# A change to a kernel

A Trainium2 kernel in raw Bass. Each change is traced through the code before it is run; then its result is given, and at the end why.

## The inputs

From the reference program:

~~~python
kernel_name = 'mk_decoder_postln_d1_seqx_r8_88a288'
~~~

The reference program's inputs, by name, type and shape:

~~~text
x: float32 [32, 64, 128]
ctx_1024: float32 [32, 64, 128]
mask_BxS2_fk1: float32 [32, 64]
L0_attn_W_aiv: float32 [128, 3072]
L0_attn_decay_bias: float32 [1024]
L0_attn_W_mix: float32 [1024, 128]
L0_attn_b_mix: float32 [128]
L0_xattn_Wp: float32 [128, 128]
L0_xattn_bp: float32 [128]
L0_ffn_routing_W: float32 [8, 128]
L0_ffn_expert_bias: float32 [8]
L0_ffn_sW1: float32 [128, 64]
L0_ffn_sb1: float32 [64]
L0_ffn_sW2: float32 [64, 128]
L0_ffn_sb2: float32 [128]
L0_ffn_rW1: float32 [8, 128, 64]
L0_ffn_rb1: float32 [8, 64]
L0_ffn_rW2: float32 [8, 64, 128]
L0_ffn_rb2: float32 [8, 128]
~~~

## The kernel

This version passes the check below. Parts that the changes do not touch are left out, as marked.

~~~python
import concourse.bass as bass
from concourse import mybir
from contextlib import ExitStack
def decoder_layer(nc, x, ctx_in, mask, w_aiv, decay_bias, w_mix, b_mix, wp, bp, routing_w,
                  expert_bias, s_w1, s_b1, s_w2, s_b2, r_w1, r_b1, r_w2, r_b2, out):
    F32, BF16, U32 = mybir.dt.float32, mybir.dt.bfloat16, mybir.dt.uint32
    ALU, ACT, AXX = mybir.AluOpType, mybir.ActivationFunctionType, mybir.AxisListType.X
    B, S, D = x.shape
    P = 128
    SEQ_T = P // S
    TILES = B * S // P
    TG = 4
    GROUPS = TILES // TG
    TOK = TG * P
    SEQ_G = TG * SEQ_T
    REC = w_mix.shape[0]
    CT = REC // P
    PAD = S + 1
    LEN = SEQ_G * PAD
    NH = 16
    DK = D // NH
    HH = NH // 2
    PAIRS = HH // 2
    UNITS = 2 * TG
    VC = DK + 1
    E, HID = r_b1.shape
    MT = E * HID // P
# ... lines 28 to 30 left out
    with ExitStack() as stack:
        def sb(name, shape, dt=F32):
            return stack.enter_context(nc.sbuf_tensor(name, shape, dt))
        def sem(name):
            return stack.enter_context(nc.semaphore(name))
# ... lines 36 to 39 left out
        wmix_sb = sb("wmix_sb", [P, CT, D])
        w1_sb = sb("w1_sb", [P, (E + 1) * HID])
# ... lines 42 to 44 left out
        wpT = sb("wpT", [P, D])
        rw_nat = sb("rw_nat", [E, D])
        rwT = sb("rwT", [P, E])
        NV = CT + MT + 1 + TILES
# ... lines 49 to 55 left out
        row_bias = sb("row_bias", [1, 2 * D + E])
        bias_bc = sb("bias_bc", [P, 2 * D + E])
        ones_row = sb("ones_row", [1, P])
        ident = sb("ident", [P, P])
        kmask = sb("kmask", [P, HH])
        sel = sb("sel", [E + 1, MT, P])
        ind = sb("ind", [SEQ_T, P], BF16)
# ... lines 63 to 67 left out
        a_buf = sb("a_buf", [P, CT, LEN])
        q_buf = sb("q_buf", [P, CT, LEN])
        h_buf = sb("h_buf", [P, CT, LEN])
        iv_buf = sb("iv_buf", [P, CT, TOK])
# ... lines 72 to 77 stand in the diff
        probT = [sb(f"probT{n}", [P, HH * S]) for n in range(2)]
        smax = sb("smax", [P, 2, HH])
        mask_q = sb("mask_q", [P, TG])
        rden = sb("rden", [P, 2, NH])
        rdenm = sb("rdenm", [P, 2, NH])
        attn = sb("attn", [P, TG, D])
        attnT = sb("attnT", [P, TOK])
        r2 = sb("r2", [P, TG, D])
        x2 = sb("x2", [P, TG, D])
        x2T = sb("x2T", [P, TOK])
        lg = sb("lg", [P, TG, E])
# ... lines 89 to 91 left out
        rt = [sb(f"rt{n}", [P, TG, E]) for n in range(12)]
        cf = sb("cf", [P, TG, E + 1])
        cfT = sb("cfT", [E + 1, TOK])
        hs = sb("hs", [P, MT + 1, TOK])
        hw = ctx_nat[:, :, :].rearrange("p (m t) d -> p m (t d)", m=MT)
        r3 = sb("r3", [P, TG, D])
        y_out = sb("y_out", [P, TG, D])
# ... lines 99 to 105 stand in the diff
        waiv_in = [sem(f"waiv_in{n}") for n in range(4)]
        small_in = sem("small_in")
        w_in = sem("w_in")
        out_done = sem("out_done")
# ... lines 110 to 114 left out
        prep_copied = sem("prep_copied")
        xb_made = sem("xb_made")
        za_ready, zi_ready, zv_ready = sem("za_ready"), sem("zi_ready"), sem("zv_ready")
# ... lines 118 to 124 stand in the diff
        dev_made = {n: sem(f"dev_made{n}") for n in (1, 2, 3)}
        rstd_made = {n: sem(f"rstd_made{n}") for n in (1, 2, 3)}
        xn_made = {n: sem(f"xn_made{n}") for n in (1, 2, 3)}
        x1T_ready, x1T_made = sem("x1T_ready"), sem("x1T_made")
        kexp_made, v2_made = sem("kexp_made"), sem("v2_made")
        score_ready, max_made, shifted = sem("score_ready"), sem("max_made"), sem("shifted")
# ... lines 131 to 133 left out
        attnT_ready, attnT_made, wp_ready = sem("attnT_ready"), sem("attnT_made"), sem("wp_ready")
        x2T_ready, x2T_made = sem("x2T_ready"), sem("x2T_made")
        lg_ready, lg_made = sem("lg_ready"), sem("lg_made")
        top_made, topi_made, topf_made = sem("top_made"), sem("topi_made"), sem("topf_made")
        nabs_made, expl_made, ln1p_made = sem("nabs_made"), sem("expl_made"), sem("ln1p_made")
        route_step = sem("route_step")
        sp_made, act_made, cf_made = sem("sp_made"), sem("act_made"), sem("cf_made")
        cfT_ready, cfT_made = sem("cfT_ready"), sem("cfT_made")
        cb_ready, hid_ready, silu_made, hw_made = sem("cb_ready"), sem("hid_ready"), sem("silu_made"), sem("hw_made")
        y_ready = sem("y_ready")
        w_in_act = sem("w_in_act")
        kb_made = sem("kb_made")
        pick_step = sem("pick_step")
        eps_col = sb("eps_col", [P, 1])
# ... lines 148 to 154 stand in the diff
        SMALL = 12
# ... lines 156 to 161 stand in the diff
        tile = lambda ap, t: ap[:, t * P:(t + 1) * P]
# ... lines 163 to 173 stand in the diff
            sp.sem_inc(out_done, 16)
            tok = lambda a: a.rearrange("(t b) s d -> (b s) t d", b=SEQ_T)
            w3 = w_aiv.rearrange("d (p c) -> d p c", p=3)
            sp.dma_start(x_nat[:, 0:TG, :], tok(x)[:, 0:TG, :]).then_inc(x_in[0], 16)
# ... lines 178 to 189 left out
            sp.dma_start(w1_sb[:, 0:E * HID].rearrange("d (e h) -> d e h", e=E),
                         r_w1.rearrange("e d h -> d e h")).then_inc(w_in, 16)
            sp.dma_start(w1_sb[:, E * HID:], s_w1).then_inc(w_in, 16)
            sp.dma_start(w2_sb[:, 0:MT, :], r_w2.rearrange("(m e) h d -> (e h) m d", e=2)).then_inc(w_in, 16)
            sp.dma_start(w2_sb[0:HID, MT, :], s_w2).then_inc(w_in, 16)
# ... lines 195 to 207 stand in the diff
            head_start(pool, v2_made)
            steps = [0]
            def step(ins):
                steps[0] += 1
                ins.then_inc(pool_step, 1)
                pool.wait_ge(pool_step, steps[0])
# ... lines 214 to 266 left out
        def _(pe):
            def prep(n):
# ... lines 269 to 277 left out
                elif name == "wp":
                    last = nc.tensor.transpose(to[:, 0:D], wp_nat[:, :], ident[:, :])
                elif name == "rw":
                    last = nc.tensor.transpose(to[:, 0:E], rw_nat[:, :], ident[0:E, 0:E])
                elif name == "bias":
                    pe.wait_ge(dve_const, 2)
                    last = nc.tensor.matmul(to[:, 0:2 * D + E], ones_row[:, :], row_bias[:, :], start=True, stop=True)
                else:
                    src, came = (x_nat, x_in) if name[0] == "x" else (ctx_nat, ctx_in_s)
                    g = int(name[1:])
                    pe.wait_ge(came[g], 16)
                    for t in range(TG):
# ... lines 290 to 334 stand in the diff
            def turn_probs(g, u):
                pe.wait_ge(exp_made, g * UNITS + u + 1)
                pe.wait_ge(pT_made, g * UNITS + u + 1)
                for p in range(PAIRS):
                    last = nc.tensor.transpose(tile(TR, p), tile(prob[u % 2], p), ident[:, :])
                last.then_inc(pT_ready, 1)
            def values(g, u):
                t, half = divmod(u, 2)
                pe.wait_ge(pT_made, g * UNITS + u + 1 + 1)
                if half == 0:
                    pe.wait_ge(v2_made, 2 * (g * TG + t + 1) + 1)
                    pe.wait_ge(attn_made, g * TG + t + 1)
                for p in range(PAIRS):
                    pair = half * PAIRS + p
                    for b in range(SEQ_T):
                        last = nc.tensor.matmul(PV[b * S:(b + 1) * S, pair * 2 * VC:(pair + 1) * 2 * VC],
                                                probT[u % 2][:, p * P + b * S:p * P + (b + 1) * S],
                                                v2[t][:, b, pair, :], start=True, stop=True)
                last.then_inc(pv_ready, 1)
            def turn(to, src):
                for t in range(TG):
                    last = nc.tensor.transpose(tile(to, t), src[:, t, :], ident[:, :])
                return last
            def turn_attn(g):
                pe.wait_ge(attn_made, g * TG + TG + 1)
                pe.wait_ge(pT_made, g * UNITS + UNITS + 1)
                turn(TR, attn).then_inc(attnT_ready, 1)
            def out_proj(g):
# ... lines 363 to 406 stand in the diff
                        if part == 0:
                            lhsT, rhs = tile(cfT, t), b2_sb[:, :]
                        elif part == 1:
# ... lines 410 to 498 stand in the diff
            row = lambda v: v.rearrange("(a n) -> a n", a=1)
            act.wait_ge(dve_const, 1)
            act.dma_start(vec_rows[0:CT, :], decay_bias.rearrange("(c p) -> c p", p=P)).then_inc(small_in, 16)
            act.dma_start(vec_rows[R_B1:R_B1 + MT, :], r_b1.rearrange("(m e) h -> m (e h)", e=2)).then_inc(small_in, 16)
            act.dma_start(vec_rows[R_B1 + MT:R_B1 + MT + 1, 0:HID], row(s_b1)).then_inc(small_in, 16)
            act.dma_start(vec_rows[R_MASK:NV, :], mask.rearrange("(t b) s -> t (b s)", b=SEQ_T)).then_inc(small_in, 16)
# ... lines 505 to 513 left out
            def prep_copy(n):
                name, src = PREP[n], prep_bank(n)
                dst = {"vec": vec[:, :], "mask": mask_key[:, :], "wp": wpT[:, :], "rw": rwT[:, :], "bias": bias_bc[:, :]}.get(name)
                if dst is None:
                    g = int(name[1:])
                    dst = xT[:, g * TOK:(g + 1) * TOK] if name[0] == "x" else flat(cT[:, g * TG:(g + 1) * TG, :])
# ... lines 520 to 537 stand in the diff
                act.wait_ge(a2_made, g * CT + ct + 1)
                nc.scalar.activation(seqs(q_buf, ct), seqs(q_buf, ct), ACT.Sqrt, bias=1.0, scale=-1.0).then_inc(s_made, 1)
            def exps(g, u):
                act.wait_ge(shifted, g * UNITS + u + 1)
                nc.scalar.activation(prob[u % 2][:, :], prob[u % 2][:, :], ACT.Exp).then_inc(exp_made, 1)
            def probs_turned(g, u):
                act.wait_ge(pT_ready, g * UNITS + u + 1 + 1)
                act.wait_ge(pv_ready, g * UNITS + max(0, u - 1) + 1)
                nc.scalar.activation(probT[u % 2][:, :], TR[:, :], ACT.Copy).then_inc(pT_made, 1)
            def deviation(n, g):
                act.wait_ge(mv_made[n], g * TG + TG)
# ... lines 549 to 620 stand in the diff
            nc.vector.memset(vec_rows[:, :], 0.0).then_inc(dve_const, 1)
            nc.vector.memset(ones_row[:, :], 1.0).then_inc(dve_const, 1)
            nc.vector.memset(eps_col[:, :], EPS).then_inc(dve_const, 1)
            nc.vector.memset(cf[:, :, E:], 1.0).then_inc(dve_const, 1)
            pads = lambda buf: buf.rearrange("p (s k) -> p s k", k=PAD)[:, :, 0]
# ... lines 626 to 636 left out
            def clamp_gate(g, ct):
                dve.wait_ge(a_made, g * CT + ct + 1)
                nc.vector.tensor_scalar(seqs(a_buf, ct), seqs(a_buf, ct), TINY, 1.0, ALU.max, ALU.min).then_inc(a_clamped, 1)
                dve.wait_ge(i_made, g * CT + ct + 1)
                dve.wait_ge(zv_ready, g * CT + ct + 1)
# ... lines 642 to 648 stand in the diff
            def scan_state(g, ct):
                at = g * CT + ct + 1
                dve.wait_ge(s_made, at)
                dve.wait_ge(iv_made, at)
                nc.vector.scalar_tensor_tensor(seqs(q_buf, ct), seqs(q_buf, ct), CLAMP, toks(iv_buf[:, ct, :]),
                                               ALU.max, ALU.mult).then_inc(sig_made, 1)
                dve.wait_ge(sig_made, at)
                dve.wait_ge(g_made, at)
                nc.vector.scalar_tensor_tensor(q_buf[:, ct, :], h_buf[:, ct, :], 1.0, q_buf[:, ct, :],
                                               ALU.min, ALU.mult).then_inc(u_made, 1)
                dve.wait_ge(u_made, at)
# ... lines 660 to 672 stand in the diff
                pv = PV[:, 0:NH * VC].rearrange("p (h c) -> p h c", c=VC)
                dve.wait_ge(pv_ready, g * UNITS + 2 * t + 2 + 1)
                nc.vector.reciprocal(rden[:, t % 2, :], pv[:, :, DK]).then_inc(rden_made, 1)
                dve.wait_ge(rden_made, g * TG + t + 1)
                dve.wait_ge(maskq_made, g + 1)
                nc.vector.tensor_scalar(rdenm[:, t % 2, :], rden[:, t % 2, :], mask_q[:, t:t + 1], None,
                                        ALU.mult).then_inc(rdenm_made, 1)
                dve.wait_ge(rdenm_made, g * TG + t + 1)
                if t == 0:
                    dve.wait_ge(attnT_ready, g + 1)
                nc.vector.tensor_tensor(attn[:, t, :].rearrange("p (h c) -> p h c", c=DK), pv[:, :, 0:DK],
                                        rdenm[:, t % 2, :].unsqueeze(2).to_broadcast([P, NH, DK]),
                                        ALU.mult).then_inc(attn_made, 1)
# ... lines 686 to 695 left out
            def normalise(n, g, r, xn):
                st, mv, ln, rs = norm_sb[n]
                dve.wait_ge(dev_made[n], g + 2)
                nc.vector.reciprocal(rs[:, :], ln[:, :]).then_inc(rstd_made[n], 1)
                dve.wait_ge(rstd_made[n], g + 2)
                for t in range(TG):
# ... lines 702 to 726 stand in the diff
                for t in range(TG):
                    nc.vector.max(top[:, t, :], lg[:, t, :]).then_inc(top_made, 1)
                for t in range(TG):
                    dve.wait_ge(top_made, g * TG + t + 1)
                    dve.nop(nofuse=True)
# ... lines 732 to 740 stand in the diff
                nc.vector.tensor_scalar(dlt[:, :, :], u[:, :, :], 1.0, None, ALU.subtract).then_inc(route_step, 1)
                nc.vector.tensor_scalar(rt[11][:, :, :], u[:, :, :], 1.0, None, ALU.is_equal).then_inc(route_step, 1)
                step(2)
                nc.vector.tensor_scalar(dg[:, :, :], dlt[:, :, :], 1e-30, None, ALU.max).then_inc(route_step, 1)
                step(4)
                nc.vector.reciprocal(rc[:, :, :], dg[:, :, :]).then_inc(route_step, 1)
                dve.wait_ge(topf_made, g + 1)
                pick = lambda n: top_f[:, :, n:n + 1].to_broadcast([P, TG, E])
                nc.vector.tensor_tensor(rt[10][:, :, :], iota_f[:, :, :], pick(0), ALU.is_equal).then_inc(pick_step, 1)
# ... lines 750 to 757 stand in the diff
                dve.wait_ge(pick_step, g * PICK + 5)
# ... lines 759 to 825 stand in the diff
        'L0_ffn_rW2', 'L0_ffn_rb2']
# ... lines 827 to 844 left out
~~~

## The check

Each version is built for the chip and then run in the instruction-level simulator with its race detector on. The run must end, and the outputs must be finite and agree with the reference within bounds. A version can fail by a data race, a semaphore race, a deadlock, NaN or inf, wrong values, a read of memory that it has not written, or a refusal by the build. The simulator fills memory that was never written with NaN and refuses most reads of bytes that still belong to an earlier tile.

## Change 1, to the kernel above

~~~diff
--- before.py
+++ after.py
@@ -72,6 +72,7 @@
         r1 = sb("r1", [P, TG, D])
         x1 = sb("x1", [P, TG, D])
         x1T = sb("x1T", [P, TOK])
+        mixT = x1T
         kexp = [sb(f"kexp{n}", [P, HH, P]) for n in range(2)]
         v2 = [sb(f"v2{n}", [P, SEQ_T, HH, 2 * VC]) for n in range(TG)]
         prob = [sb(f"prob{n}", [P, HH * S]) for n in range(2)]
@@ -99,7 +100,7 @@
         norm_sb = {n: (sb(f"st{n}", [P, TG, 6]), sb(f"mv{n}", [P, TG, 2]),
                        sb(f"ln{n}", [P, TG]), sb(f"rstd{n}", [P, TG])) for n in (1, 2, 3)}
         bank = [stack.enter_context(nc.psum_tensor(f"bank{n}", [P, 512], F32)) for n in range(8)]
-        ZA, ZI, ZV, MIX, SC0, SC1, TR, PV = bank
+        ZA, ZI, ZV, SC, TR, PV, CB, MX = bank
         x_in = [sem(f"x_in{g}") for g in range(GROUPS)]
         ctx_in_s = [sem(f"ctx_in{g}") for g in range(GROUPS)]
         key_in = sem("key_in")
@@ -118,7 +119,7 @@
         a_made, i_made, a2_made, s_made = sem("a_made"), sem("i_made"), sem("a2_made"), sem("s_made")
         a_clamped, iv_made, g_made = sem("a_clamped"), sem("iv_made"), sem("g_made")
         sig_made, u_made, h_made = sem("sig_made"), sem("u_made"), sem("h_made")
-        mix_ready = sem("mix_ready")
+        mix_ready, mixT_made, mix_turned = sem("mix_ready"), sem("mixT_made"), sem("mix_turned")
         res_made = {n: sem(f"res_made{n}") for n in (1, 2, 3)}
         st_made = {n: sem(f"st_made{n}") for n in (1, 2, 3)}
         mv_made = {n: sem(f"mv_made{n}") for n in (1, 2, 3)}
@@ -148,7 +149,7 @@
         PREP = ["vec", "mask", "x0", "wp", "rw", "bias"] + [f"x{g}" for g in range(1, GROUPS)] + \
                [f"c{g}" for g in range(GROUPS)]
         prep_at = lambda name: PREP.index(name) + 1
-        prep_bank = lambda n: (SC0, SC1, TR, PV)[n % 4]
+        prep_bank = lambda n: (SC, MX, TR, PV)[n % 4]
         PREP_BIAS, PREP_ALL = prep_at("bias"), len(PREP)
         PREP_X = [prep_at(f"x{g}") for g in range(GROUPS)]
         EARLY = prep_at("x0")
@@ -156,6 +157,7 @@
         DVE_CONSTS = 8
         ROUTE = 5
         PICK = 6
+        SQRT_AT = ((), (0, 1, 2, 3), (4, 5), (6, 7))
         seqs = lambda buf, ct: buf[:, ct, :].rearrange("p (s k) -> p s k", k=PAD)[:, :, 1:PAD]
         flat = lambda ap: ap.rearrange("p t d -> p (t d)")
         toks = lambda ap: ap.rearrange("p (s k) -> p s k", k=S)
@@ -163,11 +165,14 @@
         def head_start(engine, *sems):
             for s in sems:
                 engine.sem_inc(s, 1)
-        def groups(engine, body):
-            body(0, None)
-            with engine.Fori(1, GROUPS) as i:
-                body(i, i - 1)
-            body(None, GROUPS - 1)
+        def groups(body, engine):
+            body(0, None, None)
+            body(1, 0, None)
+            with engine.Fori(2, GROUPS) as i:
+                body(i, i - 1, i - 2)
+            body(None, GROUPS - 1, GROUPS - 2)
+            body(None, None, GROUPS - 1)
+        first = lambda g: isinstance(g, int) and g == 0
         block = stack.enter_context(nc.Block())
         @block.sync
         def _(sp):
@@ -195,13 +200,9 @@
             sp.dma_start(b2_sb[0:E, :], r_b2).then_inc(w_in, 16)
             sp.dma_start(b2_sb[E:E + 1, :], s_b2.rearrange("(a d) -> a d", a=1)).then_inc(w_in, 16)
             out_t = out.rearrange("(t b) s d -> (b s) t d", b=SEQ_T)
-            def store(gA, gB):
-                if gB is None:
-                    return
-                sp.wait_ge(xn_made[3], gB * TG + TG + 1)
-                sp.dma_start(out_t[:, bass.ds(gB * TG, TG), :], y_out[:, :, :]).then_inc(out_done, 16)
             with sp.Fori(0, GROUPS) as g:
-                store(None, g)
+                sp.wait_ge(xn_made[3], g * TG + TG + 1)
+                sp.dma_start(out_t[:, bass.ds(g * TG, TG), :], y_out[:, :, :]).then_inc(out_done, 16)
             sp.wait_ge(out_done, 16 * GROUPS + 16)
         @block.gpsimd
         def _(pool):
@@ -290,45 +291,48 @@
                         last = nc.tensor.transpose(tile(to, t), src[:, g * TG + t, :], ident[:, :])
                 last.then_inc(prep_tr, 1)
             def project(g, ct):
-                if isinstance(g, int):
+                if first(g):
                     pe.wait_ge(waiv_in[ct // 2], 16)
                 for p, (z, ready) in enumerate(((ZA, za_ready), (ZI, zi_ready), (ZV, zv_ready))):
-                    if not (isinstance(g, int) and ct == 0):
+                    if not (first(g) and ct == 0):
                         pe.wait_ge((a_made, i_made, iv_made)[p], g * CT + ct)
-                    if not isinstance(g, int) and ct == 0:
-                        if p < 2:
-                            pe.wait_ge(hw_made, (g - 1) * MT + 1)
-                        else:
-                            pe.wait_ge(res_made[3], g - 1 + 1)
                     nc.tensor.matmul(z[:, :], waiv_sb[:, p, ct * P:(ct + 1) * P], xT[:, bass.ds(g * TOK, TOK)],
                                      start=True, stop=True).then_inc(ready, 1)
-            def mix(g, ct):
-                pe.wait_ge(h_made, g * CT + ct + 1)
-                for s in range(SEQ_G):
-                    half, t = s % SEQ_T, s // SEQ_T
-                    last = nc.tensor.matmul(MIX[half * S:(half + 1) * S, t * D:(t + 1) * D],
-                                            h_buf[:, ct, s * PAD + 1:(s + 1) * PAD], wmix_sb[:, ct, :],
-                                            start=(ct == 0 and t == 0), stop=(ct == CT - 1), skip_group_check=True)
+            def mix(gA, gC, ct):
+                if ct == 0:
+                    if first(gA):
+                        pe.wait_ge(w_in_act, 16)
+                    else:
+                        pe.wait_ge(res_made[1], gA)
+                    if gC is not None:
+                        pe.wait_ge(hw_made, gC * MT + MT + 1)
+                pe.wait_ge(h_made, gA * CT + ct + 1)
+                states = h_buf[:, ct, :].rearrange("p (s k) -> p s k", k=PAD)[:, :, 1:PAD]
+                last = nc.tensor.matmul(CB[:, :], wmix_sb[:, ct, :], states, start=(ct == 0), stop=(ct == CT - 1))
                 if ct == CT - 1:
                     last.then_inc(mix_ready, 1)
+            def turn_mix(g):
+                pe.wait_ge(mixT_made, g + 1)
+                for t in range(TG):
+                    last = nc.tensor.transpose(tile(CB, t), tile(mixT, t), ident[:, :])
+                last.then_inc(mix_turned, 1)
             def scores(g, u):
                 t, half = divmod(u, 2)
-                to = (SC0, SC1)[half]
                 if u == 0:
                     pe.wait_ge(x1T_made, g + 1)
                 if half == 0:
                     pe.wait_ge(kexp_made, g * TG + t + 1)
-                if u >= 2:
-                    pe.wait_ge(shifted, g * UNITS + u - 1)
-                else:
-                    pe.wait_ge(silu_made, g * (MT + 1) + 1)
+                if u:
+                    pe.wait_ge(shifted, g * UNITS + u)
+                elif not first(g):
+                    pe.wait_ge(res_made[2], g)
                 pe.nop(nofuse=True)
-                nc.tensor.matmul(to[:, :], ind[:, :],
+                nc.tensor.matmul(SC[:, :], ind[:, :],
                                  key_bias[:, bass.ds(g * TG + t, 1), :].to_broadcast([SEQ_T, HH, S]),
                                  start=True, stop=False, skip_group_check=True)
                 rows = slice(half * S, (half + 1) * S)
                 for b in range(SEQ_T):
-                    last = nc.tensor.matmul(to[b * S:(b + 1) * S, :], x1T[rows, t * P + b * S:t * P + (b + 1) * S],
+                    last = nc.tensor.matmul(SC[b * S:(b + 1) * S, :], x1T[rows, t * P + b * S:t * P + (b + 1) * S],
                                             kexp[t % 2][rows, :, b * S:(b + 1) * S],
                                             start=False, stop=True, skip_group_check=True)
                 last.then_inc(score_ready, 1)
@@ -363,44 +367,44 @@
                 pe.wait_ge(attnT_made, g + 1)
                 pe.wait_ge(shifted, g * UNITS + UNITS)
                 for t in range(TG):
-                    nc.tensor.matmul(tile(SC0, t), ones_row[:, :], row_bias[:, D:2 * D], start=True, stop=False)
-                    last = nc.tensor.matmul(tile(SC0, t), tile(attnT, t), wpT[:, :], start=False, stop=True)
+                    nc.tensor.matmul(tile(SC, t), ones_row[:, :], row_bias[:, D:2 * D], start=True, stop=False)
+                    last = nc.tensor.matmul(tile(SC, t), tile(attnT, t), wpT[:, :], start=False, stop=True)
                 last.then_inc(wp_ready, 1)
             def turn_x2(g):
                 pe.wait_ge(xn_made[2], g * TG + TG + 1)
-                turn(SC1, x2).then_inc(x2T_ready, 1)
-            def logits(g):
+                pe.wait_ge(res_made[3], g + 1)
+                turn(MX, x2).then_inc(x2T_ready, 1)
+            def logits(gB, g):
                 pe.wait_ge(x2T_made, g + 1)
-                for t in range(TG):
-                    last = nc.tensor.matmul(TR[:, t * E:(t + 1) * E], tile(x2T, t), rwT[:, :], start=True, stop=True)
+                if gB is not None:
+                    pe.wait_ge(res_made[1], gB + 1)
+                for t in range(TG):
+                    last = nc.tensor.matmul(CB[:, t * E:(t + 1) * E], tile(x2T, t), rwT[:, :], start=True, stop=True)
                 last.then_inc(lg_ready, 1)
             def hidden(g, m):
                 width = P if m < MT else HID
-                if m == 0:
-                    pe.wait_ge(res_made[2], g + 1)
+                if m == 1:
+                    pe.wait_ge(lg_made, g + 1)
                 elif m >= 2:
                     pe.wait_ge(silu_made, g * (MT + 1) + m - 1 + 1)
-                nc.tensor.matmul((SC0, SC1)[m % 2][0:width, :], w1_sb[:, m * P:m * P + width], x2T[:, :],
+                nc.tensor.matmul((MX, CB)[m % 2][0:width, :], w1_sb[:, m * P:m * P + width], x2T[:, :],
                                  start=True, stop=True).then_inc(hid_ready, 1)
             def turn_cf(g):
                 pe.wait_ge(cf_made, g + 1)
-                for t in range(TG):
-                    last = nc.tensor.transpose(TR[0:E + 1, t * P:(t + 1) * P], cf[:, t, :], ident[:, :])
+                pe.wait_ge(silu_made, g * (MT + 1) + MT + 1)
+                for t in range(TG):
+                    last = nc.tensor.transpose(CB[0:E + 1, t * P:(t + 1) * P], cf[:, t, :], ident[:, :])
                 last.then_inc(cfT_ready, 1)
-            def spread_cf(gA, g, m):
+            def spread_cf(g, m):
                 if m == 0:
                     pe.wait_ge(cfT_made, g + 1)
-                if m < 2:
-                    if gA is not None:
-                        pe.wait_ge((a_made, i_made)[m], gA * CT + CT)
                 else:
-                    pe.wait_ge(hw_made, g * MT + m - 1 + 1)
-                nc.tensor.matmul((ZA, ZI)[m % 2][:, :], sel[:, m, :], cfT[:, :], start=True, stop=True).then_inc(cb_ready, 1)
-            def experts_out(gA, g):
-                if gA is not None:
-                    pe.wait_ge(iv_made, gA * CT + CT)
-                pe.wait_ge(silu_made, (g + 1) * (MT + 1) + 1)
-                for part in range(MT + 2):
+                    pe.wait_ge(hw_made, g * MT + m + 1)
+                nc.tensor.matmul(CB[:, :], sel[:, m, :], cfT[:, :], start=True, stop=True).then_inc(cb_ready, 1)
+            def experts_out(g, parts):
+                for part in parts:
+                    if part == 0:
+                        pe.wait_ge(silu_made, (g + 1) * (MT + 1) + 1)
                     if part >= 2:
                         pe.wait_ge(hw_made, g * MT + part)
                     for t in range(TG):
@@ -410,89 +414,101 @@
                             lhsT, rhs = tile(hs[0:HID, MT, :], t), w2_sb[0:HID, MT, :]
                         else:
                             lhsT, rhs = tile(hw[:, part - 2, :], t), w2_sb[:, part - 2, :]
-                        last = nc.tensor.matmul(ZV[:, t * D:(t + 1) * D], lhsT, rhs, start=(part == 0 and t == 0),
+                        last = nc.tensor.matmul(tile(MX, t), lhsT, rhs, start=(part == 0 and t == 0),
                                                 stop=(part == MT + 1), skip_group_check=True)
-                last.then_inc(y_ready, 1)
-            def turn_x1(gA, gB):
-                pe.wait_ge(xn_made[1], gA * TG + TG + 1)
-                if gB is not None:
-                    pe.wait_ge(cfT_made, gB + 1)
+                    if part == MT + 1:
+                        last.then_inc(y_ready, 1)
+            def turn_x1(g):
+                pe.wait_ge(xn_made[1], g * TG + TG + 1)
+                if first(g):
+                    pe.wait_ge(prep_copied, PREP_ALL)
                 else:
-                    pe.wait_ge(prep_copied, PREP_ALL)
+                    pe.wait_ge(attnT_made, g)
                 turn(TR, x1).then_inc(x1T_ready, 1)
-            def iteration(gA, gB):
-                A, Bs = gA is not None, gB is not None
+            def iteration(gA, gB, gC):
+                A, Bs, C = gA is not None, gB is not None, gC is not None
                 for q in range(TG):
-                    if Bs:
-                        if q > 1:
-                            values(gB, 2 * q - 3)
-                        scores(gB, 2 * q)
-                        scores(gB, 2 * q + 1)
                     if A:
                         project(gA, 2 * q)
-                    if Bs and q:
+                    if q == 0:
+                        if C:
+                            turn_x2(gC)
+                        if Bs:
+                            turn_x1(gB)
+                    if q and Bs:
+                        scores(gB, 2 * q)
                         turn_probs(gB, 2 * q - 2)
+                    if C and q == 1:
+                        hidden(gC, 0)
+                        hidden(gC, 1)
+                    if C and q == 2:
+                        turn_cf(gC)
+                        experts_out(gC, (0,))
+                    if C and q == 3:
+                        spread_cf(gC, 2)
+                        experts_out(gC, (2,))
                     if A:
                         project(gA, 2 * q + 1)
-                    if Bs and q:
+                    if q == 0:
+                        if Bs:
+                            scores(gB, 0)
+                        if C:
+                            logits(gB, gC)
+                    if Bs:
+                        scores(gB, 2 * q + 1)
+                    if q and Bs:
                         turn_probs(gB, 2 * q - 1)
                         values(gB, 2 * q - 2)
-                    if A and q == TG - 1:
-                        mix0(gA)
-                        mix(gA, 1)
-                if not Bs:
+                    if C and q == 1:
+                        hidden(gC, 2)
+                    if C and q == 2:
+                        spread_cf(gC, 0)
+                        experts_out(gC, (1,))
+                    if C and q == 3:
+                        spread_cf(gC, 3)
+                    if q and Bs:
+                        values(gB, 2 * q - 1)
+                    if C and q == 1:
+                        hidden(gC, 3)
+                        hidden(gC, 4)
+                    if C and q == 2:
+                        spread_cf(gC, 1)
+                    if C and q == 3:
+                        experts_out(gC, (3, 4))
+                if first(gA):
                     for n in range(EARLY, len(PREP)):
                         prep(n)
                     pe.wait_ge(w_in, 16 * 6)
                     pe.wait_ge(const_made, 3)
                     pe.wait_ge(kb_made, 2)
-                if Bs:
-                    values(gB, UNITS - 3)
+                mixes = lambda *cts: [mix(gA, gC, ct) for ct in cts if A]
+                if Bs:
                     turn_probs(gB, UNITS - 2)
+                mixes(0, 1)
+                if Bs:
+                    turn_probs(gB, UNITS - 1)
                     values(gB, UNITS - 2)
-                    turn_probs(gB, UNITS - 1)
+                if C:
+                    experts_out(gC, (5,))
+                mixes(2, 3)
+                if Bs:
+                    values(gB, UNITS - 1)
+                mixes(4, 5)
+                if Bs:
+                    turn_attn(gB)
+                mixes(6)
+                if Bs:
+                    out_proj(gB)
+                mixes(7)
                 if A:
-                    mix(gA, 2)
-                if Bs:
-                    values(gB, UNITS - 1)
-                    turn_attn(gB)
-                if A:
-                    mix(gA, 3)
-                if Bs:
-                    out_proj(gB)
-                if A:
-                    mix(gA, 4)
-                if Bs:
-                    turn_x2(gB)
-                if A:
-                    mix(gA, 5)
-                if Bs:
-                    logits(gB)
-                    for m in range(MT + 1):
-                        hidden(gB, m)
-                if A:
-                    mix(gA, 6)
-                    mix(gA, 7)
-                if Bs:
-                    turn_cf(gB)
-                    for m in range(MT):
-                        spread_cf(gA, gB, m)
-                    experts_out(gA, gB)
-                if A:
-                    turn_x1(gA, gB)
-            def mix0(g):
-                if isinstance(g, int):
-                    pe.wait_ge(w_in_act, 16)
-                else:
-                    pe.wait_ge(res_made[1], g)
-                mix(g, 0)
+                    turn_mix(gA)
             head_start(pe, score_ready, pT_ready, pv_ready, attnT_ready, x1T_ready)
             pe.wait_ge(ident_made, 1)
             pe.wait_ge(small_in, 16 * SMALL)
             for n in range(EARLY):
                 prep(n)
             pe.wait_ge(prep_copied, EARLY)
-            groups(pe, iteration)
+            groups(iteration, pe)
         @block.scalar
         def _(act):
             head_start(act, silu_made, pT_made, dev_made[1], dev_made[2], dev_made[3])
@@ -520,18 +536,17 @@
                 act.wait_ge(prep_tr, n + 1)
                 nc.scalar.activation(dst, src[:, 0:dst.shape[1]], ACT.Copy).then_inc(prep_copied, 1)
             def gates(g, ct):
-                first = isinstance(g, int)
                 act.wait_ge(za_ready, g * CT + ct + 1)
-                if not first:
+                if not first(g):
                     act.wait_ge(h_made, (g - 1) * CT + ct + 1)
                 nc.scalar.activation(seqs(a_buf, ct), toks(ZA[:, :]), ACT.Sigmoid, bias=vec[:, ct:ct + 1]).then_inc(a_made, 1)
                 act.wait_ge(zi_ready, g * CT + ct + 1)
-                if not first:
+                if not first(g):
                     act.wait_ge(sig_made, (g - 1) * CT + ct + 1)
                 nc.scalar.activation(iv_buf[:, ct, :], ZI[:, :], ACT.Sigmoid).then_inc(i_made, 1)
             def square(g, ct):
                 act.wait_ge(a_clamped, g * CT + ct + 1)
-                if not isinstance(g, int):
+                if not first(g):
                     act.wait_ge(h_made, (g - 1) * CT + ct + 1)
                 nc.scalar.activation(seqs(q_buf, ct), seqs(a_buf, ct), ACT.Square).then_inc(a2_made, 1)
             def gate_sqrt(g, ct):
@@ -549,72 +564,79 @@
                 act.wait_ge(rstd_made[n], g + 1)
                 nc.scalar.activation(norm_sb[n][2][:, :], norm_sb[n][1][:, :, 1], ACT.Sqrt,
                                      bias=eps_col[:, :]).then_inc(dev_made[n], 1)
-            def iteration(gA, gB):
-                A, Bs = gA is not None, gB is not None
+            def iteration(gA, gB, gC):
+                A, Bs, C = gA is not None, gB is not None, gC is not None
+                if C:
+                    deviation(2, gC)
+                if Bs:
+                    deviation(1, gB)
                 for q in range(TG):
                     if A:
                         gates(gA, 2 * q)
                     if Bs and q:
                         probs_turned(gB, 2 * q - 2)
+                    if q == 0:
+                        if C:
+                            act.wait_ge(x2T_ready, gC + 1)
+                            nc.scalar.activation(x2T[:, :], MX[:, :], ACT.Copy).then_inc(x2T_made, 1)
+                        if Bs:
+                            act.wait_ge(x1T_ready, gB + 2)
+                            nc.scalar.activation(x1T[:, :], TR[:, :], ACT.Copy).then_inc(x1T_made, 1)
+                    if C and q == 2:
+                        act.wait_ge(cfT_ready, gC + 1)
+                        nc.scalar.activation(cfT[:, :], CB[0:E + 1, :], ACT.Copy).then_inc(cfT_made, 1)
                     if A:
                         gates(gA, 2 * q + 1)
                     if Bs and q:
                         probs_turned(gB, 2 * q - 1)
+                    if C and q == 1:
+                        for m in range(MT + 1):
+                            silu(gC, m)
+                    if Bs or (C and q == 1):
+                        nc.scalar.preload_act_table_set("natural_log_exp_and_others")
                     if Bs:
                         exps(gB, 2 * q)
+                    if C and q == 1:
+                        act.wait_ge(nabs_made, gC + 1)
+                        nc.scalar.activation(rt[1][:, :, :], rt[0][:, :, :], ACT.Exp).then_inc(expl_made, 1)
+                    if Bs:
                         exps(gB, 2 * q + 1)
+                    if C and q == 1:
+                        act.wait_ge(route_step, gC * ROUTE + 1)
+                        nc.scalar.activation(rt[3][:, :, :], rt[2][:, :, :], ACT.Ln).then_inc(ln1p_made, 1)
                     if A:
                         square(gA, 2 * q)
                         square(gA, 2 * q + 1)
-                    if A and q == 1:
-                        for ct in range(0, 4):
+                        for ct in SQRT_AT[q]:
                             gate_sqrt(gA, ct)
-                if A and not Bs:
-                    for ct in range(4, CT):
-                        gate_sqrt(gA, ct)
+                    if C and q == 1:
+                        act.wait_ge(sp_made, gC + 1)
+                        nc.scalar.activation(rt[9][:, :, :], rt[8][:, :, :], ACT.Sqrt).then_inc(act_made, 1)
+                if first(gA):
                     for n in range(EARLY, len(PREP)):
                         prep_copy(n)
                 if Bs:
                     probs_turned(gB, UNITS - 2)
                     probs_turned(gB, UNITS - 1)
-                    if A:
-                        gate_sqrt(gA, 4)
-                        gate_sqrt(gA, 5)
                     act.wait_ge(attnT_ready, gB + 2)
                     nc.scalar.activation(attnT[:, :], TR[:, :], ACT.Copy).then_inc(attnT_made, 1)
-                    if A:
-                        gate_sqrt(gA, 6)
-                        gate_sqrt(gA, 7)
-                    deviation(2, gB)
-                    act.wait_ge(x2T_ready, gB + 1)
-                    nc.scalar.activation(x2T[:, :], SC1[:, :], ACT.Copy).then_inc(x2T_made, 1)
-                    for m in range(MT + 1):
-                        silu(gB, m)
-                    nc.scalar.preload_act_table_set("natural_log_exp_and_others")
-                    act.wait_ge(nabs_made, gB + 1)
-                    nc.scalar.activation(rt[1][:, :, :], rt[0][:, :, :], ACT.Exp).then_inc(expl_made, 1)
-                    act.wait_ge(route_step, gB * ROUTE + 1)
-                    nc.scalar.activation(rt[3][:, :, :], rt[2][:, :, :], ACT.Ln).then_inc(ln1p_made, 1)
-                    act.wait_ge(sp_made, gB + 1)
-                    nc.scalar.activation(rt[9][:, :, :], rt[8][:, :, :], ACT.Sqrt).then_inc(act_made, 1)
-                    act.wait_ge(cfT_ready, gB + 1)
-                    nc.scalar.activation(cfT[:, :], TR[0:E + 1, :], ACT.Copy).then_inc(cfT_made, 1)
+                if C:
+                    deviation(3, gC)
                 if A:
-                    deviation(1, gA)
-                    act.wait_ge(x1T_ready, gA + 2)
-                    nc.scalar.activation(x1T[:, :], TR[:, :], ACT.Copy).then_inc(x1T_made, 1)
-                if Bs:
-                    deviation(3, gB)
+                    act.wait_ge(mix_ready, gA + 1)
+                    if Bs:
+                        act.wait_ge(score_ready, (gB + 1) * UNITS + 1)
+                    nc.scalar.activation(mixT[:, :], CB[:, :], ACT.Copy).then_inc(mixT_made, 1)
             def silu(g, m):
                 width = P if m < MT else HID
                 act.wait_ge(hid_ready, g * (MT + 1) + m + 1)
-                nc.scalar.activation(hs[0:width, m, :], (SC0, SC1)[m % 2][0:width, :], ACT.Silu,
+                nc.scalar.activation(hs[0:width, m, :], (MX, CB)[m % 2][0:width, :], ACT.Silu,
                                      bias=vec[0:width, R_B1 + m:R_B1 + m + 1]).then_inc(silu_made, 1)
             for n in range(EARLY):
                 prep_copy(n)
             act.wait_ge(prep_copied, EARLY)
             act.wait_ge(dve_const, DVE_CONSTS)
-            groups(act, iteration)
+            groups(iteration, act)
         @block.vector
         def _(dve):
             head_start(dve, attn_made, hw_made, res_made[3], rstd_made[1], rstd_made[2], rstd_made[3], xn_made[1], xn_made[2], xn_made[3])
@@ -642,7 +664,7 @@
                 nc.vector.tensor_tensor(iv_buf[:, ct, :], ZV[:, :], iv_buf[:, ct, :], ALU.mult).then_inc(iv_made, 1)
             def scan_decay(g, ct):
                 dve.wait_ge(a_clamped, g * CT + ct + 1)
-                if not isinstance(g, int) and ct == 0:
+                if not first(g) and ct == 0:
                     dve.wait_ge(mix_ready, g)
                 nc.vector.tensor_tensor_scan(h_buf[:, ct, :], a_buf[:, ct, :], restart[:, :], 0.0,
                                              ALU.mult, ALU.add).then_inc(g_made, 1)
@@ -660,13 +682,12 @@
                 nc.vector.tensor_tensor_scan(h_buf[:, ct, :], a_buf[:, ct, :], q_buf[:, ct, :], 0.0,
                                              ALU.mult, ALU.add).then_inc(h_made, 1)
             def shift(g, u):
-                to = (SC0, SC1)[u % 2]
                 s3 = lambda a: a.rearrange("p (h k) -> p h k", k=S)
                 dve.wait_ge(score_ready, g * UNITS + u + 1 + 1)
-                nc.vector.tensor_reduce(smax[:, u % 2, :], s3(to[:, :]), AXX, ALU.max).then_inc(max_made, 1)
+                nc.vector.tensor_reduce(smax[:, u % 2, :], s3(SC[:, :]), AXX, ALU.max).then_inc(max_made, 1)
                 dve.wait_ge(max_made, g * UNITS + u + 1)
                 dve.wait_ge(pT_ready, g * UNITS + max(0, u - 1) + 1)
-                nc.vector.tensor_tensor(s3(prob[u % 2][:, :]), s3(to[:, :]),
+                nc.vector.tensor_tensor(s3(prob[u % 2][:, :]), s3(SC[:, :]),
                                         smax[:, u % 2, :].unsqueeze(2).to_broadcast([P, HH, S]),
                                         ALU.subtract).then_inc(shifted, 1)
             def attend(g, t):
@@ -702,25 +723,25 @@
                     nc.vector.tensor_scalar(xn[:, t, :], r[:, t, :], mv[:, t, 0:1], rs[:, t:t + 1],
                                             ALU.subtract, ALU.mult).then_inc(xn_made[n], 1)
             def residual1(g):
-                dve.wait_ge(mix_ready, g + 1)
+                dve.wait_ge(mix_turned, g + 1)
                 dve.wait_ge(xb_made, g + 1)
-                nc.vector.tensor_tensor(flat(r1[:, :, :]), MIX[:, :],
+                nc.vector.tensor_tensor(flat(r1[:, :, :]), CB[:, :],
                                         x_nat[:, bass.ds(g * TG, TG), :].rearrange("p t d -> p (t d)"),
                                         ALU.add).then_inc(res_made[1], 1)
                 stats(1, g, r1)
-            def norm1(gA):
-                dve.wait_ge(x1T_ready, gA + 1)
-                normalise(1, gA, r1, x1)
+            def norm1(g):
+                dve.wait_ge(x1T_ready, g + 1)
+                normalise(1, g, r1, x1)
             def residual2(g):
                 dve.wait_ge(wp_ready, g + 1)
                 for t in range(TG):
-                    last = nc.vector.scalar_tensor_tensor(r2[:, t, :], tile(SC0, t), mask_q[:, t:t + 1], x1[:, t, :],
+                    last = nc.vector.scalar_tensor_tensor(r2[:, t, :], tile(SC, t), mask_q[:, t:t + 1], x1[:, t, :],
                                                           ALU.mult, ALU.add)
                 last.then_inc(res_made[2], 1)
                 stats(2, g, r2)
             def route_logits(g):
                 dve.wait_ge(lg_ready, g + 1)
-                nc.vector.tensor_tensor(lg[:, :, :], TR[:, 0:TG * E].rearrange("p (t e) -> p t e", e=E),
+                nc.vector.tensor_tensor(lg[:, :, :], CB[:, 0:TG * E].rearrange("p (t e) -> p t e", e=E),
                                         bias_bc[:, None, 2 * D:].to_broadcast([P, TG, E]), ALU.add).then_inc(lg_made, 1)
                 dve.wait_ge(lg_made, g + 1)
                 nc.vector.scalar_tensor_tensor(rt[0][:, :, :], lg[:, :, :], -1.0, lg[:, :, :], ALU.mult, ALU.min).then_inc(nabs_made, 1)
@@ -732,9 +753,9 @@
                     nc.vector.max_index(top_i[:, t, :], top[:, t, :], lg[:, t, :]).then_inc(topi_made, 1)
                 dve.wait_ge(topi_made, g * TG + TG)
                 nc.vector.tensor_copy(top_f[:, :, :], top_i[:, :, :]).then_inc(topf_made, 1)
-            def route_combine(g):
+            e, u, dlt, dg, rc = rt[1], rt[2], rt[4], rt[5], rt[6]
+            def route_log(g):
                 step = lambda n: dve.wait_ge(route_step, g * ROUTE + n)
-                e, u, dlt, dg, rc = rt[1], rt[2], rt[4], rt[5], rt[6]
                 dve.wait_ge(expl_made, g + 1)
                 nc.vector.tensor_scalar(u[:, :, :], e[:, :, :], 1.0, None, ALU.add).then_inc(route_step, 1)
                 step(1)
@@ -750,8 +771,9 @@
                 nc.vector.tensor_tensor(rt[7][:, :, :], iota_f[:, :, :], pick(1), ALU.is_equal).then_inc(pick_step, 1)
                 dve.wait_ge(pick_step, g * PICK + 2)
                 nc.vector.tensor_tensor(rt[10][:, :, :], rt[10][:, :, :], rt[7][:, :, :], ALU.add).then_inc(pick_step, 1)
+            def route_softplus(g):
                 dve.wait_ge(ln1p_made, g + 1)
-                step(5)
+                dve.wait_ge(route_step, g * ROUTE + 5)
                 nc.vector.tensor_tensor(rt[3][:, :, :], rt[3][:, :, :], rc[:, :, :], ALU.mult).then_inc(pick_step, 1)
                 dve.wait_ge(pick_step, g * PICK + 4)
                 nc.vector.tensor_tensor(rt[3][:, :, :], rt[3][:, :, :], rt[11][:, :, :], ALU.add).then_inc(pick_step, 1)
@@ -759,67 +781,82 @@
                 nc.vector.tensor_tensor(rt[3][:, :, :], rt[3][:, :, :], e[:, :, :], ALU.mult).then_inc(pick_step, 1)
                 dve.wait_ge(pick_step, g * PICK + 6)
                 nc.vector.scalar_tensor_tensor(rt[8][:, :, :], lg[:, :, :], 0.0, rt[3][:, :, :], ALU.max, ALU.add).then_inc(sp_made, 1)
+            def route_combine(g):
                 dve.wait_ge(act_made, g + 1)
                 nc.vector.tensor_tensor(cf[:, :, 0:E], rt[9][:, :, :], rt[10][:, :, :], ALU.mult).then_inc(cf_made, 1)
             def weigh(g, m):
                 dve.wait_ge(cb_ready, g * MT + m + 1)
                 dve.wait_ge(silu_made, g * (MT + 1) + m + 1 + 1)
-                nc.vector.tensor_tensor(hw[:, m, :], (ZA, ZI)[m % 2][:, :], hs[:, m, :], ALU.mult).then_inc(hw_made, 1)
+                nc.vector.tensor_tensor(hw[:, m, :], CB[:, :], hs[:, m, :], ALU.mult).then_inc(hw_made, 1)
             def residual3(g):
                 dve.wait_ge(y_ready, g + 1)
-                nc.vector.tensor_tensor(flat(r3[:, :, :]), ZV[:, :], flat(x2[:, :, :]), ALU.add).then_inc(res_made[3], 1)
+                nc.vector.tensor_tensor(flat(r3[:, :, :]), MX[:, :], flat(x2[:, :, :]), ALU.add).then_inc(res_made[3], 1)
                 stats(3, g, r3)
             def norm3(g):
                 dve.wait_ge(out_done, 16 * g + 16)
                 normalise(3, g, r3, y_out)
-            def iteration(gA, gB):
-                A, Bs = gA is not None, gB is not None
-                if Bs:
+            def iteration(gA, gB, gC):
+                A, Bs, C = gA is not None, gB is not None, gC is not None
+                if C:
+                    normalise(2, gC, r2, x2)
+                if Bs:
+                    norm1(gB)
                     dve.wait_ge(prep_copied, PREP_ALL)
                     nc.vector.tensor_copy(mask_q[:, :], vec[:, bass.ds(R_MASK + gB * TG, TG)]).then_inc(maskq_made, 1)
                 for q in range(TG):
                     for n in (2 * q, 2 * q + 1):
                         if A:
                             clamp_gate(gA, n)
+                        if C and n == 4:
+                            route_combine(gC)
                         if Bs:
-                            shift(gB, n)
-                    if Bs and q >= 2:
-                        attend(gB, q - 2)
+                            if n % 2 == 0 and q >= 2:
+                                attend(gB, q - 2)
+                            if q:
+                                shift(gB, n)
+                        if C and n == 7:
+                            weigh(gC, 2)
+                    if q == 0:
+                        if Bs:
+                            shift(gB, 0)
+                            shift(gB, 1)
+                        if C:
+                            route_logits(gC)
+                    if C and q == 1:
+                        route_log(gC)
                     if A:
                         scan_decay(gA, 2 * q)
                         scan_decay(gA, 2 * q + 1)
+                    if C and q == 1:
+                        route_softplus(gC)
+                    if C and q == 2:
+                        weigh(gC, 0)
                     if A and q >= 2:
-                        scan_state(gA, 2 * q - 4)
-                        scan_state(gA, 2 * q - 3)
+                        for ct in SQRT_AT[q - 1][:2]:
+                            scan_state(gA, ct)
+                    if C and q == 2:
+                        weigh(gC, 1)
+                    if C and q == 3:
+                        weigh(gC, 3)
+                    if A and q >= 2:
+                        for ct in SQRT_AT[q - 1][2:]:
+                            scan_state(gA, ct)
                 if Bs:
                     attend(gB, 2)
+                if A:
+                    scan_state(gA, 6)
+                    scan_state(gA, 7)
+                if Bs:
                     attend(gB, 3)
-                if A:
-                    scan_state(gA, 4)
+                if C:
+                    residual3(gC)
                 if Bs:
                     residual2(gB)
                 if A:
-                    scan_state(gA, 5)
-                if Bs:
-                    normalise(2, gB, r2, x2)
-                if A:
-                    scan_state(gA, 6)
-                if Bs:
-                    route_logits(gB)
-                if A:
-                    scan_state(gA, 7)
-                if A:
                     residual1(gA)
-                if Bs:
-                    route_combine(gB)
-                    for m in range(MT):
-                        weigh(gB, m)
-                if A:
-                    norm1(gA)
-                if Bs:
-                    residual3(gB)
-                    norm3(gB)
-            groups(dve, iteration)
+                if C:
+                    norm3(gC)
+            groups(iteration, dve)
 _INS = ['x', 'ctx_1024', 'mask_BxS2_fk1', 'L0_attn_W_aiv', 'L0_attn_decay_bias', 'L0_attn_W_mix',
         'L0_attn_b_mix', 'L0_xattn_Wp', 'L0_xattn_bp', 'L0_ffn_routing_W', 'L0_ffn_expert_bias',
         'L0_ffn_sW1', 'L0_ffn_sb1', 'L0_ffn_sW2', 'L0_ffn_sb2', 'L0_ffn_rW1', 'L0_ffn_rb1',
~~~

### Trace

1. Hunks in order.
 - `mixT = x1T` aliases one SBUF buffer.
 - Banks become ZA, ZI, ZV, SC, TR, PV, CB, MX, and preps use SC, MX, TR, PV.
 - New semaphores `mixT_made` and `mix_turned`; new table `SQRT_AT`.
 - `groups` becomes a three-stage pipeline (gA, gB, gC). `first(g)` replaces `isinstance(g, int)`.
 - SP: `store` is inlined in the loop.
 - PE: `project` drops its hw/res waits. `mix` writes CB transposed, and `turn_mix` turns it back. `scores` uses one bank, SC. `out_proj` uses SC, `turn_x2` MX, `logits` CB, `hidden` MX/CB, `turn_cf` CB, `spread_cf` CB. `experts_out` takes parts into MX. The iteration is reordered.
 - ACT: same stages, with a mixT copy. DVE: the routing is split in three, `weigh` reads CB, `residual3` reads MX.

2. Schedule of `groups`: body(0,-,-), body(1,0,-), loop from (2,1,0), then (-,G-1,G-2) and (-,-,G-1). All three engines call the same function, so stages line up. `first(1)` is False, so `mix` at gA=1 waits `res_made[1]` ≥ 1, which residual1(0) supplies.

3. Does mixT overwrite x1T too early? ACT waits `score_ready` ≥ (gB+1)*8+1. With the head start of 1, that means all eight scores of gB are complete. The later x1T copy follows `x1T_ready`, raised by PE after `turn_mix`, and the Trainium skill's TensorE page says matmuls complete in program order. With gB None no scores exist yet. The alias holds.

4. ZA, ZI and ZV: their former second users, `spread_cf` and `experts_out`, have moved to CB and MX. Only `project` writes them, and the waits on `a_made`, `i_made`, `iv_made` ≥ g*CT+ct cover the previous reader. Removing the other waits costs nothing.

5. SC: scores(g,0) waits `res_made[2]` ≥ g, the residual2 that read out_proj's result. For u=1..7, `shifted` ≥ g*8+u means shift(u-1) has read the bank. `out_proj` waits all eight. Group 0 follows turn_x1's wait on `prep_copied` ≥ PREP_ALL, so the preps in SC are drained.

6. CB for a middle trip (2,1,0). `logits` waits `res_made[1]` ≥ 2, so residual1(1) has read it. hidden(1) waits `lg_made` ≥ 1. hidden(3) waits `silu_made` ≥ 3: head start plus silu 0 and 1, the right reader. MT is 4, as the parts up to 5 imply. `turn_cf` waits `silu_made` ≥ 5, meaning silu 0 to 3, and m=3 was the last CB half. `spread_cf(0)` waits `cfT_made` ≥ 1; spread_cf(m) waits `hw_made` ≥ m+1, head start plus weigh 0..m-1. mix(ct=0) waits `hw_made` ≥ 5, all four weighs. CB is ordered throughout.

7. MX: turn_x2 waits `res_made[3]` ≥ g+1, which with the head start is residual3(g-1). hidden(0) follows `logits`, whose `x2T_made` wait covers ACT's read. hidden(2) waits silu 0, hidden(4) waits silu 2. experts_out part 0 waits `silu_made` ≥ 6, which is silu 4. The bank is safe, but part 0 also has SBUF operands.

8. What orders part 0's operands? It uses `lhsT, rhs = tile(cfT, t), b2_sb[:, :]`. b2_sb is covered by `pe.wait_ge(w_in, 16 * 6)` in the first iteration. cfT is written by ACT: `nc.scalar.activation(cfT[:, :], CB[0:E + 1, :], ACT.Copy).then_inc(cfT_made, 1)`. The only PE wait on it is in `spread_cf`: `if m == 0: pe.wait_ge(cfT_made, g + 1)`. Formerly all `spread_cf` calls preceded `experts_out`. Now q=2 issues `turn_cf(gC)` and then `experts_out(gC, (0,))`; spread_cf(gC, 0) comes only after project(gA, 5), scores(gB, 5), turn_probs(gB, 3) and values(gB, 2).

9. Can another wait imply cfT_made? Between `turn_cf` and part 0, the only PE wait is `silu_made` ≥ (g+1)*5+1. ACT issues the silus at q=1 and the cfT copy at q=2, so silu 4 precedes the copy and says nothing of it. Moreover `turn_cf` waited `cf_made`, which follows `act_made`, an ACT instruction after the silus. The wait is therefore already satisfied when part 0 is reached.

10. Trip gC=0: PE finishes the transposes into CB and runs straight on to four matmuls reading cfT. ACT starts the copy once `cfT_ready` reaches 1, and that increment sits on the transpose before these matmuls. The copy's write and the matmuls' read of cfT have no order either way. On this first trip the matmul can even meet bytes never written; in later trips it meets the previous group's combination weights. No printed line closes this.

11. Remaining places, for deadlock. In q=1, PE issues hidden 0 to 4 around turn_probs(1) and values(0), values(1). ACT does probs_turned(1) before the silus, so values(1) can proceed and hidden 3 and 4 follow. ACT's Exp needs `nabs_made` from DVE at q=0. The Ln needs route_step 1, whose DVE wait `expl_made` is met by that Exp. The Sqrt follows route_softplus, and DVE reaches route_combine at n=4. None of these forms a cycle.

12. DVE attend(0) at n=4 needs `pv_ready` ≥ g*8+3, that is values 0 and 1, issued at the end of q=1. PE's values(2) needs `attn_made` ≥ g*4+2, which that attend gives. weigh(0) at q=2 needs spread_cf(0), which waits only the cfT copy. residual3 needs part 5, issued before mix(2); it comes after scan_state(7) on DVE. These close. The Pool body is left out and cannot be checked here.

13. Weighing: the one fault found is the unordered cfT access between ACT's copy and part 0 on PE, present on every group and every schedule. Its symptom could also appear as an unwritten read or NaN at gC=0, since the race detector needs both accesses. The missing order is the root, and a data race on cfT is the likeliest first report.

Verdict before the run: it fails with a data race (chance of passing: 4 in 100).

### Result

The version read memory that it had not written, or went out of bounds.

~~~text
RuntimeError: Attempt to read data for sbuf tensor cfT (id: 79) accessed memory that's uninitialized
~~~

## Trying a fix

Steps 8 to 10 found this fault. The message's sbuf tensor `cfT` (id: 79) is the left operand of `experts_out` part 0, reached on trip gC=0 before ACT's first copy. Part 0 itself must wait for `cfT_made`; the wait in `spread_cf` must stay, because it also protects CB.

~~~diff
--- before.py
+++ after.py
@@ -405,4 +405,5 @@
                 for part in parts:
                     if part == 0:
+                        pe.wait_ge(cfT_made, g + 1)
                         pe.wait_ge(silu_made, (g + 1) * (MT + 1) + 1)
                     if part >= 2:
~~~

`cfT_made` at g+1 puts part 0 after this group's copy, and the next copy still follows a later `turn_cf`. The wait adds no cycle: before the copy ACT needs only `project(gA, 4)`, `turn_probs(gB, 2)` and `turn_cf`, all issued earlier by PE. Other bank and operand handovers appear closed. The main remaining risk is a fault hidden by the early stop, perhaps involving the left-out Pool body. Chance of passing: 80 in 100.

The patched version passed the check.

The run confirms that the added wait cures the fault, and the check found no second fault behind the early stop; the run was not made on a chip. Part 0 and `project(gA, 5)` now wait behind ACT's copy. Two phrases need correcting. The old wait "must stay" is false: part 0's earlier PE wait already covers `spread_cf(gC, 0)`. "ACT needs only" is false too: `probs_turned` also waits on `pv_ready`, hence `values(gB, 0)`, and `gates` on DVE's `h_made`.

## Why change 1 failed

The deciding rule is in the code: a PE wait does not protect what the PE issues before it, and before the change every `spread_cf`, with the `cfT_made` wait at m=0, came before `experts_out`.

A chip could be harmed too (not run). The Trainium skill's architecture overview says engines synchronize only through semaphores. The matmul could take leftover bytes at gC=0 and, likely, the previous group's weights later.

The trace in hindsight. Steps 8 to 10 reached the true place and the missing wait; step 13 chose the wrong symptom. It ranked the fault as a data race and named the unwritten read only as a possibility, although its clause "since the race detector needs both accesses" argues for the unwritten read: at gC=0 the matmul is the earlier access. Step 10 called the order open in either direction and did not time the two sides. The copy needs `cfT_ready`, while the PE's next matmul has only a `silu_made` wait that step 9 had shown to be met.

To carry over. When a consumer is moved ahead of the call that held its engine's only wait on a buffer, the consumer needs a wait of its own or another ordering after the producer. To forecast the report, find the first trip on which the buffer is read. If the producer starts only on a signal raised just before that read, the buffer has no earlier write, and the read is one that the simulator checks, as it did this matmul's, forecast an unwritten read ahead of a data race.
